# A change to a kernel

A Trainium2 kernel in raw Bass. Each change is traced through the code before it is run; then its result is given, and at the end why.

## The inputs

The reference program's inputs, by name, type and shape:

~~~text
x: float32 [128, 128, 512]
adj: bool [128, 128, 128]
L0_gnn_map_w: float32 [512, 512]
L0_gnn_map_b: float32 [512]
L0_gnn_q_w: float32 [512, 512]
L0_gnn_q_b: float32 [512]
L0_gnn_k_w: float32 [512, 512]
L0_gnn_k_b: float32 [512]
L0_gnn_gcn_map_w: float32 [512, 512]
L0_gnn_gcn_map_b: float32 [512]
L0_gnn_gcn_W: float32 [64, 64]
L1_gnn_Wq: float32 [512, 256]
L1_gnn_Wk: float32 [512, 256]
L1_gnn_Wv: float32 [512, 256]
L1_gnn_Wo: float32 [256, 512]
L1_gnn_bo: float32 [512]
~~~

## The kernel

This version passes the check below. Parts that the changes do not touch are left out, as marked.

~~~python
import math
from contextlib import ExitStack
import concourse.bass as bass
from concourse import mybir
F32 = mybir.dt.float32
U32 = mybir.dt.uint32
BF16 = mybir.dt.bfloat16
F16 = mybir.dt.float16
U8 = mybir.dt.uint8
ALU = mybir.AluOpType
ACT = mybir.ActivationFunctionType
AX_X = mybir.AxisListType.X
AX_XY = mybir.AxisListType.XY
RED = bass.bass_isa.ReduceOp
P = 128
# ... lines 16 to 18 left out
M, M_OUT, V, V_OUT, Q, K, LQ, LK, WO, LV, LV_OUT = range(11)
SCALED = 11
BLOCKED = 1e30
# ... lines 22 to 32 left out
UNITS = (
    (("s1a", -4), ("s1b", -4), ("m01", 2), ("m23", 2), ("wo", -5), ("va", 2), ("lv", -4), ("vb", 3)),
    (("q01", 1), ("o1e", -5), ("q23", 1), ("o1o", -4), ("norm", 1), ("unused", B_MAX), ("k01", 1), ("lq", -3), ("k23", 1), ("nt", 1),
     ("lk", -3), ("wo", -5)),
)
# ... lines 38 to 61 stand in the diff
    units = {}
    def __init__(self, n, i, graphs):
        self.n, self.i, self.graphs = n, i, graphs
        self.late = n >= graphs - LATE
        self.odd = n % 2
    def at(self, f):
        if self.i is None:
            return f(self.n)
        rate = f(self.n + UNROLL) - f(self.n)
        assert f(self.n) > 0 or rate == 0
        return f(self.n) + self.i * rate if rate else f(self.n)
# ... lines 73 to 76 left out
    def unit(self, name, back=0):
        return self.units[self.n - back, name]
FIRST_SLOT = -6
FIRST_MIXED = 0
# ... lines 81 to 84 left out
        return
    engine.wait_ge(sem, count)
def settle(engine, sem, loop):
# ... lines 88 to 97 stand in the diff
    H = D // gcn_W.shape[0]
    DK = D // H
    C = D // P
    INNER = Wq.shape[1]
# ... lines 102 to 107 left out
    Slot.units = place_units(B)
    with ExitStack() as ctx:
        def sb(name, shape, dt=F32):
            return ctx.enter_context(nc.sbuf_tensor(name, shape, dt))
        def sem(name):
            return ctx.enter_context(nc.semaphore(name))
        w_m = [sb(f"w_m_{s}", [P, C, D], F16) for s in ("hi", "lo")]
        w_q = [sb(f"w_q_{s}", [P, C, D], F16) for s in ("hi", "lo")]
        w_k = [sb(f"w_k_{s}", [P, C, D], F16) for s in ("hi", "lo")]
        w_v = [sb(f"w_v_{s}", [P, C, D], F16) for s in ("hi", "lo")]
        w_lq = [sb(f"w_lq_{s}", [P, C, INNER], F16) for s in ("hi", "lo")]
        w_lk = [sb(f"w_lk_{s}", [P, C, INNER], F16) for s in ("hi", "lo")]
# ... lines 120 to 160 left out
        h1_hl = sb("h1_hl", [P, 2, 2, D], F16)
# ... lines 162 to 168 left out
        q_sb, k_sb = qk_sb[:, 0], qk_sb[:, 1]
        q_hl, k_hl = qk_hl[:, 0], qk_hl[:, 1]
# ... lines 171 to 193 left out
        lq_hl = sb("lq_hl", [P, 2, C1, 2 * P], F16)
        lk_hl = sb("lk_hl", [P, 2, C1, 2 * P], F16)
# ... lines 196 to 215 left out
        norm = sb("norm", [P, 2 * H])
# ... lines 217 to 224 left out
        s_ps = ctx.enter_context(nc.psum_tensor("s_ps", [P, 2, 4, P], F32))
        c_ps = ctx.enter_context(nc.psum_tensor("c_ps", [P, 2, 4 * P], F32))
        unit_ps = ctx.enter_context(nc.psum_tensor("unit_ps", [P, BANKS, 4 * P], F32))
# ... lines 228 to 247 left out
        lw_done = sem("lw_done")
        x_in = [sem(f"x_in{i}") for i in range(2)]
        a_in = [sem(f"a_in{i}") for i in range(4)]
# ... lines 251 to 256 stand in the diff
        o1_in = [sem(f"o1_in{i}") for i in range(2)]
        y_out = [sem(f"y_out{i}") for i in range(2)]
        unit_full = sem("unit_full")
        unit_out = [sem(f"unit_out{i}") for i in range(BANKS)]
        s_full = sem("s_full")
# ... lines 262 to 283 left out
        e_hi = sem("e_hi")
        e_lo = sem("e_lo")
# ... lines 286 to 293 left out
        q_hi = sem("q_hi")
        q_lo = sem("q_lo")
        k_hi = sem("k_hi")
# ... lines 297 to 328 left out
        PREP = ([("turn_m", c) for c in range(C)] + [("turn_gcn", 0), ("top_m", 0), ("top_m", 1)]
# ... lines 330 to 335 left out
        def prep_at(kind, part=0):
            full = PREP.index((kind, part)) + 1
# ... lines 338 to 346 left out
        def _(sp):
# ... lines 348 to 369 left out
            def turn_o1(s):
                if s.has(-5):
                    sp.wait_ge(o1_lo, s.at(lambda t: t - 5 + 1))
                    settle(sp, settled_sp, s.i)
                    if s.has(-7):
                        sp.wait_ge(unit_full, s.unit("wo", back=2).full)
# ... lines 376 to 379 left out
            def turn_h1(s):
                if s.has(-2):
                    sp.wait_ge(h1_lo, s.at(lambda t: t - 2 + 1))
                    settle(sp, settled_sp, s.i)
                    back = 3 if s.odd else 2
                    if s.has(-4 - back):
# ... lines 386 to 392 stand in the diff
                    settle(sp, settled_sp, s.i)
                    if s.has(-behind - 2):
                        sp.wait_ge(unit_full, s.unit("o1e" if behind == 4 else "o1o", back=1).full)
# ... lines 396 to 399 left out
            def turn_e(s, part, ready):
                if s.has(0):
                    sp.wait_ge(ready, s.at(lambda t: t + 1))
                    settle(sp, settled_sp, s.i)
                    wait(sp, av_full, s.at(lambda t: t if t != B - 1 else t - 1))
                    settle(sp, settled_sp, s.i)
                    sp.dma_start_transpose(ec_of(s)[:, part], e_hl_of(s)[:, part].rearrange("p h n -> p (h n)")).then_inc(
                        et_last if s.n == B - 1 else et_in, 16)
# ... lines 408 to 414 left out
            def load_residual(s):
                if s.has(0):
                    wait(sp, x1_done, s.at(lambda t: t - 1))
                    settle(sp, settled_sp, s.i)
                    sp.dma_start(xres[:, s.n % 2, :], x[s.graph(0)]).then_inc(xres_in[s.n % 2], 16)
            def store(s):
                if s.has(-5):
                    u = s.unit("wo")
                    sp.wait_ge(unit_out[u.bank], u.before + 1)
                    settle(sp, settled_sp, s.i)
                    sp.dma_start(out[s.graph(-5)], ybuf[:, s.n % 2, :]).then_inc(y_out[s.n % 2], 16)
            def turn_x(s):
                for a in range(2):
                    if s.has(3 + a):
                        sp.wait_ge(h_lo, s.at(lambda t: t + 3 + a + 1))
                        settle(sp, settled_sp, s.i)
                        if s.has(0):
                            sp.wait_ge(unit_full, s.unit("vb", back=3).full)
# ... lines 433 to 442 left out
            def slot(s):
# ... lines 444 to 453 left out
                else:
# ... lines 455 to 460 left out
                    turn_e(s, 1, e_lo)
                    store(s)
                    turn_p1(s, 3)
            load_x(Slot(-5, None, B))
            load_columns(st_map, map_w, map_in)
            load_first_weights()
            first = Slot(-3, None, B)
            turn_x(first)
            load_adj(first)
            load_x(first)
            load_other_weights()
# ... lines 472 to 501 stand in the diff
            store(e)
            turn_o1(g)
            store(f)
            store(g)
            for i in range(2):
                sp.wait_ge(y_out[i], 16 * (B // 2))
        @block.gpsimd
        def _(pool):
# ... lines 510 to 538 left out
            def h1_lower(s):
                if s.has(-2):
                    pool.wait_ge(h1_hi, s.at(lambda t: t - 2 + 1))
                    a = s.n % 2
                    nc.gpsimd.tensor_tensor(h1_hl[:, a, 1, :], h1_sb[:, a, :], h1_hl[:, a, 0, :],
                                            ALU.subtract).then_inc(h1_lo, 1)
            def result_base(s, a=0):
                if s.has(a - 5):
                    wait(pool, y_out[(s.n + a) % 2], s.at(lambda t: 16 * ((t + a - 5) // 2)))
                    nc.gpsimd.tensor_tensor(ybuf[:, (s.n + a) % 2, :], x1[:, (s.n + a - 5) % 8, :], bias_o[:, :],
                                            ALU.add).then_inc(y_base, 1)
            def o1_lower(s, behind):
                if s.has(-behind):
                    pool.wait_ge(o1_hi, s.at(lambda t: t - behind + 1))
                    b = (s.n - behind) % 2
                    nc.gpsimd.tensor_tensor(o_hl[:, b, 1, :], o1_sb[:, b, :], o_hl[:, b, 0, :], ALU.subtract).then_inc(o1_lo, 1)
            def p1_lower(s, behind):
                if s.has(-behind):
                    pool.wait_ge(p1_hi, s.at(lambda t: t - behind + 1))
                    b = (s.n - behind) % 2
                    nc.gpsimd.tensor_tensor(p1_hl[:, b, 1], p1_sb[:, b], p1_hl[:, b, 0], ALU.subtract).then_inc(p1_lo, 1)
            def e_lower(s):
                if s.has(0):
                    pool.wait_ge(e_hi, s.at(lambda t: t + 1))
                    nc.gpsimd.tensor_tensor(e_hl[:, 1], e_sb[:, :, :], e_hl[:, 0], ALU.subtract).then_inc(e_lo, 1)
# ... lines 564 to 576 left out
            def q_lower(s, half):
                if s.has(1):
                    pool.wait_ge(q_hi, s.at(lambda t: t + 1 + half + 1))
# ... lines 580 to 586 stand in the diff
                    wait(pool, x1_done, s.at(lambda t: t - 2))
# ... lines 588 to 593 stand in the diff
                        pool.wait_ge(unit_out[u.bank], u.before + 1)
                    settle(pool, settled_pool, s.i)
                    nc.gpsimd.tensor_scalar(block1[:, s.n % 4, :], adj_in[:, s.n % 4, :], -1.0, BLOCKED, ALU.add,
                                            ALU.mult).then_inc(blocked1, 1)
            def squares_last(s):
                if s.has(1):
                    pool.wait_ge(sq_rest_done, s.at(lambda t: (t + 1) // 2 + 1))
                    nc.gpsimd.tensor_tensor(sq_parts[2], sq_rest[:, :, :], sq_parts[1], ALU.subtract).then_inc(sq_last_done, 1)
            def norm_rows(s):
                if s.has(1):
                    u = s.unit("norm")
                    pool.wait_ge(unit_out[u.bank], u.before + 1)
                    nc.gpsimd.tensor_tensor(norm[:, :], sq_sum[:, :], plus_half[:, :], ALU.pow).then_inc(norm_done, 1)
                    if s.has(-1):
                        pool.wait_ge(unit_full, s.unit("nt", back=2).full)
# ... lines 609 to 621 left out
            def norm_l1(s):
# ... lines 623 to 643 left out
                    pool.wait_ge(ln0_step, before + 3)
                    nc.gpsimd.tensor_tensor(shift0[:, :], nm0[:, :], rstd0[:, :], ALU.mult).then_inc(ln0_step, 1)
            def slot(s):
# ... lines 647 to 653 stand in the diff
                    norm_rows(s)
                    q_lower(s, 1)
                    e_lower(s)
                    result_base(s)
                    norm_l1(s)
                    o1_lower(s, 4)
# ... lines 660 to 666 stand in the diff
                    m_lower(s)
                    p1_lower(s, 3)
                    norm_l1(s)
                    norm_l0(s)
            norm_l0(Slot(-4, None, B))
            x_lower(Slot(-3, None, B))
# ... lines 673 to 675 left out
            early, before_0 = Slot(-2, None, B), Slot(-1, None, B)
            norm_l0(early)
            m_lower(early)
# ... lines 679 to 719 stand in the diff
            def exp_rows(e, neg, heads, done, sums=None):
                for h in range(heads):
                    if sums is None:
# ... lines 723 to 727 left out
            def scores_exp(s):
                if s.has(0):
                    wait(act, den_done, s.at(lambda t: t - 1))
                    act.wait_ge(mx_done, s.at(lambda t: t + 1))
                    nc.scalar.activation(neg_mx[:, :], mx[:, :], ACT.Copy, bias=LOG_EXP_SCALE, scale=-SCALE).then_inc(neg_mx_done, 1)
                    act.wait_ge(neg_mx_done, s.at(lambda t: t + 1))
                    exp_rows(e_of(s), neg_mx[:, :], H, e_done, row_sum[:, s.n % 2, :])
            def l1_exp(s, behind):
# ... lines 736 to 742 left out
                    wait(act, p1_in[b], s.at(lambda t: 16 * ((t - behind) // 2)))
                    nc.scalar.activation(p1_hl[:, b, 0], p1_sb[:, b], ACT.Copy).then_inc(p1_hi, 1)
# ... lines 745 to 751 stand in the diff
                if s.has(ahead):
                    u = s.unit(name)
                    act.wait_ge(unit_out[u.bank], u.before + 1)
                    wait(act, av_full, s.at(lambda t: t + ahead - 3))
                    nc.scalar.activation(v_sb[:, 0, (s.n + ahead) % 4, :, 0:DK],
                                         v_rows_sb[:, s.n % 2 + ahead - 2, :].rearrange("p (h d) -> p h d", h=H),
                                         ACT.Copy).then_inc(v_hi, 1)
            def lv_upper(s):
                if s.has(-4):
                    u = s.unit("lv")
                    act.wait_ge(unit_full, u.full)
                    if s.has(-7):
                        act.wait_ge(unit_full, s.unit("o1o", back=3).full)
# ... lines 765 to 768 left out
            def h1_rows(s):
                if s.has(-1):
                    a = (s.n - 1) % 2
                    act.wait_ge(ln1_step, s.at(lambda t: 4 * t))
                    wait(act, h1_lo, s.at(lambda t: t - 2))
                    nc.scalar.activation(h1_sb[:, a, :], x1[:, (s.n - 1) % 8, :], ACT.Relu, bias=shift1[:, 0:1],
                                         scale=rstd1[:, 0:1]).then_inc(h1_done, 1)
            def h1_upper(s):
                if s.has(-1):
                    a = (s.n - 1) % 2
                    act.wait_ge(h1_done, s.at(lambda t: t))
                    wait(act, h1_in, s.at(lambda t: 16 * (t - 2)))
                    nc.scalar.activation(h1_hl[:, a, 0, :], h1_sb[:, a, :], ACT.Copy).then_inc(h1_hi, 1)
# ... lines 782 to 792 left out
            def o1_upper(s, behind):
                if s.has(-behind):
                    u = s.unit("o1e" if behind == 5 else "o1o")
                    act.wait_ge(unit_out[u.bank], u.before + 1)
                    b = (s.n - behind) % 2
                    wait(act, o1_in[b], s.at(lambda t: 16 * ((t - behind) // 2)))
                    nc.scalar.activation(o_hl[:, b, 0, :], o1_sb[:, b, :], ACT.Copy).then_inc(o1_hi, 1)
            def qk_upper(s, name, src, dst, half, done):
                if s.has(1):
                    u = s.unit(f"{name}{2 * half}{2 * half + 1}")
                    act.wait_ge(unit_out[u.bank], u.before + 1)
                    wait(act, s_full, s.at(lambda t: t + 1))
                    c = slice(2 * half, 2 * half + 2)
                    nc.scalar.activation(dst[:, 0, c, :], src[:, c, :], ACT.Copy).then_inc(done, 1)
            def squares(s):
                if s.has(2):
                    u = s.unit("m23")
                    act.wait_ge(unit_out[u.bank], u.before + 1)
                    if s.has(0):
                        act.wait_ge(unit_full, s.unit("norm", back=1).full)
                    nc.scalar.activation(sq_t[:, :, :], m_sb[:, :, :], ACT.Square).then_inc(squared, 1)
            def m_upper(s):
                if s.has(2):
                    b = (s.n + 2) // 2 % 2
                    u = s.unit("m23")
                    act.wait_ge(unit_out[u.bank], u.before + 1)
                    wait(act, c_full, s.at(lambda t: t))
                    nc.scalar.activation(m_hl[:, b, 0], m_sb[:, :, :], ACT.Copy).then_inc(m_hi, 1)
            def lqk_upper(s, name, dst, k):
                if s.has(-3):
                    u = s.unit(name)
                    act.wait_ge(unit_full, u.full)
                    if s.has(-5):
                        act.wait_ge(unit_full, s.unit("s1b", back=1).full)
                    nc.scalar.activation(dst[:, 0].rearrange("p c n -> p (c n)"), unit_ps[:, u.bank, :], ACT.Copy,
                                         scale=unscale[:, k:k + 1]).then_inc(lqk_hi, 1)
# ... lines 829 to 857 left out
            def split_upper(kind, dst, c, k, scaled):
                ps, _, _, full = prep_at(kind, c)
                act.wait_ge(scale_done, scaled)
                act.wait_ge(prep_full, full)
# ... lines 862 to 868 left out
            early, before_0 = Slot(-2, None, B), Slot(-1, None, B)
# ... lines 870 to 893 left out
            for c in range(3):
                split_upper("turn_k", w_k, c, K, 4)
            qk_upper(before_0, "q", q_sb, q_hl, 0, q_hi)
            split_upper("turn_k", w_k, 3, K, 4)
# ... lines 898 to 901 left out
            qk_upper(before_0, "q", q_sb, q_hl, 1, q_hi)
            v_upper(early, "va", 2)
            v_upper(early, "vb", 3)
            qk_upper(before_0, "k", k_sb, k_hl, 0, k_hi)
# ... lines 906 to 939 stand in the diff
        def _(dve):
            def scores_mask(s):
                if s.has(0):
# ... lines 943 to 953 stand in the diff
            def gate(s):
                if s.has(0):
# ... lines 956 to 961 left out
            def e_lower(s):
                if s.has(0):
                    dve.wait_ge(e_hi, s.at(lambda t: t + 1))
                    nc.vector.tensor_tensor(e_hl_of(s)[:, 1], e_of(s), e_hl_of(s)[:, 0], ALU.subtract).then_inc(e_lo, 1)
            def l1_mask(s, behind):
                if s.has(-behind):
                    b = (s.n - behind) % 2
                    u = s.unit("s1a" if behind == 4 else "s1b")
                    dve.wait_ge(unit_full, s.unit("s1b").full)
# ... lines 971 to 973 left out
                    nc.vector.tensor_tensor(
# ... lines 975 to 977 left out
                        ALU.add).then_inc(unit_out[u.bank], 1)
            def l1_max(s, behind):
                if s.has(-behind):
                    b = (s.n - behind) % 2
                    u = s.unit("s1a" if behind == 4 else "s1b")
                    dve.wait_ge(unit_out[u.bank], u.before + 1)
                    wait(dve, neg_lmx_done, s.at(lambda t: t - behind - 1))
                    nc.vector.tensor_reduce(lmx[:, b, :], p1_sb[:, b], AX_X, ALU.max).then_inc(lmx_done, 1)
            def features(s, name, dst, c0, factor, bias):
                u = s.unit(name)
                dve.wait_ge(unit_full, u.full)
                nc.vector.scalar_tensor_tensor(
                    out=dst[:, c0:c0 + 2, :], in0=unit_ps[:, u.bank, :].rearrange("p (c n) -> p c n", c=2), scalar=factor,
                    in1=bias[:, c0:c0 + 2].unsqueeze(2).broadcast_to([P, 2, 2 * P]), op0=ALU.mult,
                    op1=ALU.add).then_inc(unit_out[u.bank], 1)
# ... lines 993 to 997 left out
            def q_features(s, half):
                if s.has(1):
                    wait(dve, q_lo, s.at(lambda t: t + 1 - 1 + half))
                    features(s, f"q{2 * half}{2 * half + 1}", q_sb, 2 * half, qk_factor[:, 0:1], col_qb)
            def k_features(s, half):
                if s.has(1):
                    features(s, f"k{2 * half}{2 * half + 1}", k_sb, 2 * half, qk_factor[:, 1:2], col_kb)
            def k_lower(s, half):
                if s.has(1):
                    dve.wait_ge(k_hi, s.at(lambda t: t + 1 + half + 1))
                    c = slice(2 * half, 2 * half + 2)
                    nc.vector.tensor_tensor(k_hl[:, 1, c, :], k_sb[:, c, :], k_hl[:, 0, c, :], ALU.subtract).then_inc(k_lo, 1)
            def v_features(s, name, a):
                if s.has(2 + a):
                    u = s.unit(name)
                    dve.wait_ge(unit_full, u.full)
                    wait(dve, v_lo, s.at(lambda t: t + a + 1))
                    nc.vector.scalar_tensor_tensor(out=v_rows_sb[:, a, :], in0=unit_ps[:, u.bank, :], scalar=v_scale[:, 0:1],
                                                   in1=bias_v[:, :], op0=ALU.mult, op1=ALU.add).then_inc(unit_out[u.bank], 1)
            def lv_lower(s):
                if s.has(-4):
# ... lines 1019 to 1021 left out
                    nc.vector.scalar_tensor_tensor(
# ... lines 1023 to 1025 left out
                        op1=ALU.subtract).then_inc(unit_out[u.bank], 1)
            def lqk_lower(s, name, dst, k, n):
                if s.has(-3):
                    u = s.unit(name)
                    dve.wait_ge(lqk_hi, s.at(lambda t: t - 3 + n + 1))
                    nc.vector.scalar_tensor_tensor(
                        out=dst[:, 1].rearrange("p c n -> p (c n)"), in0=unit_ps[:, u.bank, :], scalar=unscale[:, k:k + 1],
                        in1=dst[:, 0].rearrange("p c n -> p (c n)"), op0=ALU.mult,
                        op1=ALU.subtract).then_inc(unit_out[u.bank], 1)
# ... lines 1035 to 1044 left out
            def o1_rows(s, behind):
                if s.has(-behind):
                    u = s.unit("o1e" if behind == 5 else "o1o")
                    dve.wait_ge(unit_full, u.full)
# ... lines 1049 to 1053 left out
                    nc.vector.tensor_tensor(
                        o1_sb[:, (s.n - behind) % 2, :].rearrange("p (h d) -> p h d", h=H1), o1[:, :, 0:DH],
                        inverse.unsqueeze(2).broadcast_to([P, H1, DH]), ALU.mult).then_inc(unit_out[u.bank], 1)
            def norm_sums(s):
                if s.has(1):
                    u = s.unit("norm")
                    dve.wait_ge(unit_full, u.full)
                    wait(dve, norm_done, s.at(lambda t: (t + 1) // 2))
                    nc.vector.tensor_scalar(sq_sum[:, :], unit_ps[:, u.bank, 0:2 * H], least_norm[:, 0:1],
                                            THRESHOLD, ALU.max, ALU.mult).then_inc(unit_out[u.bank], 1)
# ... lines 1064 to 1067 left out
            def threshold_rows(s):
                if s.has(1):
                    u = s.unit("nt")
                    dve.wait_ge(unit_full, u.full)
                    wait(dve, c_full, s.at(lambda t: t + 1))
                    nc.vector.tensor_copy(norm_t[:, :], unit_ps[:, u.bank, 0:P])
                    nc.vector.tensor_tensor(norm_r[:, :, :, :].rearrange("p g c n -> p (g c) n"),
                                            unit_ps[:, u.bank, P:2 * P].unsqueeze(1).broadcast_to([P, 2 * C, P]),
                                            norm_mask[:, :].unsqueeze(2).broadcast_to([P, 2 * C, P]),
                                            ALU.mult).then_inc(unit_out[u.bank], 1)
            def attended(s):
# ... lines 1079 to 1101 left out
            def x1_stats(s):
# ... lines 1103 to 1110 left out
            def result(s):
                if s.has(-5):
                    u = s.unit("wo")
                    dve.wait_ge(unit_full, u.full)
                    dve.wait_ge(y_base, s.at(lambda t: t - 4))
                    nc.vector.scalar_tensor_tensor(out=ybuf[:, s.n % 2, :], in0=unit_ps[:, u.bank, :], scalar=y_scale[:, 0:1],
                                                   in1=ybuf[:, s.n % 2, :], op0=ALU.mult,
                                                   op1=ALU.add).then_inc(unit_out[u.bank], 1)
# ... lines 1119 to 1166 left out
            def peaks(kind, n, k):
                ps, _, _, full = prep_at(kind, 0)
                dve.wait_ge(prep_full, full)
                nc.vector.tensor_reduce(peak[0:n, k:k + 1], ps[0:n, 0:P], AX_X, ALU.max).then_inc(peak_done, 1)
            def tops(kind):
                ps, out, _, full = prep_at(kind, 1)
                dve.wait_ge(prep_full, full)
# ... lines 1174 to 1189 left out
            def root_powers(cols, given, step):
                nc.vector.tensor_scalar(limit[:, cols], given, SQUARE_MIN, None, ALU.max).then_inc(limit_step, 1)
# ... lines 1192 to 1196 left out
            def scale_m():
# ... lines 1198 to 1203 left out
                dve.sem_inc(scale_done, 1)
                dve.sem_inc(out, 1)
# ... lines 1206 to 1213 left out
            def scale_v():
# ... lines 1215 to 1217 left out
                dve.sem_inc(out, 1)
# ... lines 1219 to 1234 left out
                dve.sem_inc(scale_done, 1)
            def scale_q():
                top, out = tops("top_q")
                root_powers(slice(Q, Q + 1), top[:, 0:1], 24)
                scales(slice(Q, Q + 1), 27)
                dve.sem_inc(out, 1)
# ... lines 1241 to 1243 left out
                dve.sem_inc(scale_done, 1)
            def scale_k():
# ... lines 1246 to 1248 left out
                dve.sem_inc(out, 1)
# ... lines 1250 to 1252 left out
                dve.sem_inc(scale_done, 1)
            def tops_l():
# ... lines 1255 to 1257 left out
                dve.sem_inc(out, 1)
            def scale_l():
# ... lines 1260 to 1272 left out
                dve.sem_inc(scale_done, 1)
# ... lines 1274 to 1285 left out
            early, before_0 = Slot(-2, None, B), Slot(-1, None, B)
# ... lines 1287 to 1292 left out
            ps, out, _, full = prep_at("turn_gcn")
            dve.wait_ge(prep_full, full)
            nc.vector.tensor_copy(gcn_bd_t[:, :], ps[:, 0:P]).then_inc(out, 1)
            peaks("top_m", C + 1, 0)
# ... lines 1297 to 1302 left out
            for c in range(C):
                split_lower("turn_m", w_m, c, M, 0)
                if c == 1:
# ... lines 1306 to 1314 stand in the diff
            scale_q()
            split_lower("make_v", w_v, 3, V, C)
            square_rest(early)
            ps, out, _, full = prep_at("bias_v")
            dve.wait_ge(prep_full, full)
# ... lines 1320 to 1322 left out
            peaks("top_k", 1, 3)
            for c in range(3):
                split_lower("turn_q", w_q, c, Q, 2 * C)
# ... lines 1326 to 1331 left out
            q_features(before_0, 0)
            split_lower("turn_k", w_k, 3, K, 3 * C)
            q_features(before_0, 1)
            norm_sums(before_0)
            k_features(before_0, 0)
            peaks("top_l", 4, 4)
            k_lower(before_0, 0)
            tops_l()
            k_features(before_0, 1)
            k_lower(before_0, 1)
            dve.wait_ge(ones_in, ONES)
# ... lines 1343 to 1391 stand in the diff
        def _(pe):
            pe.wait_ge(consts, 7)
            def start_prep(kind, c=0):
# ... lines 1395 to 1407 left out
            def gather_top(kind, first, n):
                nc.tensor.transpose(start_prep(kind, 0)[0:n, 0:P], largest[:, first:first + n], ident[:, :]).then_inc(prep_full, 1)
# ... lines 1410 to 1425 left out
            def start_unit(s, name):
                u = s.unit(name)
                wait(pe, unit_out[u.bank], u.before)
                if u.last and u.last[1] == "s1a":
                    both = s.units[u.last[0], "s1b"]
                    pe.wait_ge(unit_out[both.bank], both.before + 1)
                return unit_ps[:, u.bank]
# ... lines 1433 to 1447 left out
            def row_pairs(outs, mv, st, cols, last=True):
                for c in range(len(outs[0])):
                    for n, (a, b) in enumerate(((0, 0), (0, 1), (1, 0))):
                        for half in range(2):
                            r = slice(half * DK, (half + 1) * DK)
                            ins = nc.tensor.matmul(outs[half][c], st[r, a, c, cols], mv[r, b, c, cols],
                                                   start=n == 0 and (last or c == 0), stop=last and n == 2)
                return ins
            def columns(g):
                return slice(g * P, (g + 1) * P)
            def scores(s):
# ... lines 1459 to 1464 stand in the diff
            def cosines(s):
                if s.has(0):
                    wait(pe, ec_done, s.at(lambda t: t))
                    parts = m_hl[:, s.n // 2 % 2]
                    row_pairs([[c_ps[:, a, c * P:(c + 1) * P] for c in range(C)] for a in range(2)], parts, parts,
                              columns(s.n % 2), last=False)
                    u = s.unit("nt", back=1 + s.n % 2)
                    pe.wait_ge(unit_out[u.bank], u.before + 1)
# ... lines 1473 to 1477 left out
            def l1_scores(s):
                if s.has(-4):
                    u = s.unit("lk", back=1)
                    pe.wait_ge(unit_out[u.bank], u.before + 1)
                    banks = [start_unit(s, "s1a"), start_unit(s, "s1b")]
# ... lines 1483 to 1486 left out
            def weighted_sums(s):
                if s.has(-1):
                    pe.wait_ge(et_last if s.n == B else et_in, 32 if s.n == B else s.at(lambda t: 32 * t))
# ... lines 1490 to 1498 left out
            def norms(s):
# ... lines 1500 to 1509 left out
            def turn_norms(s):
                if s.has(1):
                    pe.wait_ge(norm_split, s.at(lambda t: 2 * ((t + 1) // 2 + 1)))
                    ps = start_unit(s, "nt")
                    nc.tensor.matmul(ps[:, 0:P], norm_parts[:, 0:P], ident16[:, :], start=True, stop=True)
                    nc.tensor.matmul(ps[:, P:2 * P], norm_parts[:, 2 * H:2 * H + P], ident16[:, :], start=True,
                                     stop=True).then_inc(unit_full, 1)
            def l1_sums(s, behind):
                if s.has(-behind):
                    g = s.n - behind
                    pe.wait_ge(p1_in[g % 2], s.at(lambda t: 16 * ((t - behind) // 2 + 1)))
                    if behind == 5:
                        u = s.unit("lv", back=1)
                        pe.wait_ge(unit_out[u.bank], u.before + 1)
# ... lines 1524 to 1530 left out
            def output(s):
                if s.has(-5):
                    b = (s.n - 5) % 2
                    pe.wait_ge(o1_in[b], s.at(lambda t: 16 * ((t - 5) // 2 + 1)))
                    ps = start_unit(s, "wo")
                    rows(ps, w_o, o_t[:, b]).then_inc(unit_full, 1)
# ... lines 1537 to 1540 left out
            def qk_part(s, name, w, half):
# ... lines 1542 to 1555 left out
            def l1_values(s):
                if s.has(-4):
                    ps = start_unit(s, "lv")
                    for a in range(2):
                        ins = rows(ps[:, a * INNER:(a + 1) * INNER], w_lv, h1_t[:, (s.n - 4) // 2 % 2, a])
# ... lines 1561 to 1567 stand in the diff
                    pe.wait_ge(lw_done, len(st_l))
                scores(s)
                cosines(s)
                if s.odd:
                    qk_part(s, "q", w_q, 0)
                    l1_sums(s, 5)
                    qk_part(s, "q", w_q, 1)
                    weighted_sums(s)
                    l1_sums(s, 4)
                    norms(s)
                    qk_part(s, "k", w_k, 0)
# ... lines 1579 to 1592 left out
            early, before_0 = Slot(-2, None, B), Slot(-1, None, B)
# ... lines 1594 to 1626 left out
            qk_part(before_0, "q", w_q, 0)
            turn("turn_k", st_k, 3)
            qk_part(before_0, "q", w_q, 1)
            norms(before_0)
            evicted("turn_k")
            qk_part(before_0, "k", w_k, 0)
            pe.wait_ge(square_sum, 2 + len(st_l))
            gather_top("top_l", L_FIRST, 4)
            qk_part(before_0, "k", w_k, 1)
            spread_top("top_l", 4, 4)
            pe.wait_ge(ones_in, ONES)
# ... lines 1638 to 1672 stand in the diff
    import numpy as np
    import concourse.bacc as bacc
    from concourse.bass_utils import run_bass_kernel_spmd
# ... lines 1676 to 1688 left out
~~~

## The check

Each version is built for the chip and then run in the instruction-level simulator with its race detector on. The run must end, and the outputs must be finite and agree with the reference within bounds. A version can fail by a data race, a semaphore race, a deadlock, NaN or inf, wrong values, a read of memory that it has not written, or a refusal by the build. The simulator fills memory that was never written with NaN and refuses most reads of bytes that still belong to an earlier tile.

## Change 1, to the kernel above

~~~diff
--- before.py
+++ after.py
@@ -38,24 +38,26 @@
 BANKS = 4
 PREP_BANKS = 4
 LATE = 2
+WRITTEN_OUT = 3
 LATE_UNITS = (
-    (-2, "s1a"), (-2, "s1b"), (-2, "wo"), (-2, "lv"), (-1, "lq"), (-1, "lk"), (0, "lv"), (-1, "o1e"), (0, "s1a"), (0, "s1b"),
-    (-1, "o1o"), (1, "lq"), (1, "lk"), (-1, "wo"), (2, "s1a"), (2, "s1b"), (1, "o1e"), (1, "o1o"), (0, "wo"), (2, "lv"),
-    (1, "wo"), (3, "o1e"), (2, "wo"), (3, "o1o"), (3, "wo"), (4, "wo"),
+    (-3, "q01"), (-3, "o1e"), (-3, "q23"), (-3, "o1o"), (-3, "norm"), (-3, "k01"), (-3, "k23"), (-3, "nt"), (-3, "wo"),
+    (-1, "last_a"), (-1, "last_b"), (-3, "lq"), (-3, "lk"), (-2, "lv"), (-2, "s1a"), (-2, "s1b"), (-2, "wo"), (-1, "lq"), (-1, "lk"),
+    (0, "lv"), (-1, "o1e"), (-1, "o1o"), (0, "s1a"), (0, "s1b"), (1, "lq"), (1, "lk"), (1, "unused"), (-1, "wo"), (2, "s1a"),
+    (2, "s1b"), (2, "lv"), (0, "wo"), (1, "o1e"), (1, "o1o"), (3, "o1e"), (1, "wo"), (3, "o1o"), (2, "wo"), (3, "wo"), (4, "wo"),
 )
 class Unit:
     def __init__(self, bank, before, full, last):
         self.bank, self.before, self.full, self.last = bank, before, full, last
 def place_units(graphs):
-    order = [(u, what, 0 <= u + ahead < graphs) for u in range(FIRST_SLOT, graphs - LATE) for what, ahead in UNITS[u % 2]]
-    order += [(graphs + u, what, True) for u, what in LATE_UNITS]
+    order = [(u, what, 0 <= u + ahead < graphs) for u in range(FIRST_SLOT, graphs - WRITTEN_OUT) for what, ahead in UNITS[u % 2]]
+    order += [(graphs + u, what, what != "unused") for u, what in LATE_UNITS]
     units, used, last, full = {}, [0] * BANKS, [None] * BANKS, 0
     for place, (u, what, there) in enumerate(order):
         bank = place % BANKS
         units[u, what] = Unit(bank, used[bank], full + 1, last[bank])
         if there:
             used[bank] += 1
-            full += 1
+            full += not what.startswith("last")
             last[bank] = (u, what)
     return units
 class Slot:
@@ -88,10 +90,10 @@
     if loop is not None:
         engine.sem_inc(sem, 1)
 def over_slots(engine, graphs, body):
-    for n in range(FIRST_MIXED, graphs - LATE):
+    for n in range(FIRST_MIXED, graphs - WRITTEN_OUT):
         body(Slot(n, None, graphs))
 def late_slots(graphs):
-    return [Slot(n, None, graphs) for n in range(graphs - LATE, graphs + 5)]
+    return [Slot(n, None, graphs) for n in range(graphs - WRITTEN_OUT, graphs + 5)]
 def build(nc, x, adj, map_w, map_b, q_w, q_b, k_w, k_b, gcn_map_w, gcn_map_b, gcn_W, Wq, Wk, Wv, Wo, bo, out):
     B, S, D = x.shape
     assert S == P and B % UNROLL == 0
@@ -251,6 +253,7 @@
         xres_in = [sem(f"xres_in{i}") for i in range(2)]
         h_in = sem("h_in")
         h1_in = sem("h1_in")
+        h1_last = sem("h1_last")
         et_in = sem("et_in")
         et_last = sem("et_last")
         p1_in = [sem(f"p1_in{i}") for i in range(2)]
@@ -386,7 +389,8 @@
                         sp.wait_ge(unit_full, s.unit("lv", back=back).full)
                     settle(sp, settled_sp, s.i)
                     sp.dma_start_transpose(h1_t[:, (s.n - 2) // 2 % 2, s.n % 2].rearrange("p s c n -> p (s c) n"),
-                                           h1_hl[:, s.n % 2].rearrange("p s n -> p (s n)")).then_inc(h1_in, 16)
+                                           h1_hl[:, s.n % 2].rearrange("p s n -> p (s n)")).then_inc(
+                        h1_last if s.n >= B else h1_in, 16)
             def turn_p1(s, behind):
                 if s.has(-behind):
                     sp.wait_ge(p1_lo, s.at(lambda t: t - behind + 1))
@@ -472,30 +476,36 @@
             for n in (-2, -1):
                 slot(Slot(n, None, B))
             over_slots(sp, B, slot)
-            a, b, c, d, e, f, g = late_slots(B)
+            z, a, b, c, d, e, f, g = late_slots(B)
+            turn_h1(z)
+            load_residual(z)
+            turn_o1(z)
+            turn_e(z, 0, e_hi)
+            turn_e(z, 1, e_lo)
             turn_o1(a)
             turn_h1(a)
             load_residual(a)
+            store(z)
             turn_e(a, 0, e_hi)
             turn_e(a, 1, e_lo)
-            turn_h1(b)
-            store(a)
             load_residual(b)
             turn_e(b, 0, e_hi)
             turn_e(b, 1, e_lo)
+            turn_h1(b)
+            turn_h1(c)
             turn_p1(a, 4)
+            turn_h1(d)
             turn_p1(a, 3)
-            turn_h1(c)
-            turn_h1(d)
+            store(a)
             turn_o1(b)
+            turn_o1(c)
             turn_p1(c, 4)
             turn_p1(c, 3)
-            turn_o1(c)
             store(b)
             turn_p1(e, 4)
+            turn_p1(e, 3)
+            store(c)
             turn_o1(d)
-            store(c)
-            turn_p1(e, 3)
             turn_o1(e)
             store(d)
             turn_o1(f)
@@ -580,7 +590,7 @@
                     c = slice(2 * half, 2 * half + 2)
                     nc.gpsimd.tensor_tensor(q_hl[:, 1, c, :], q_sb[:, c, :], q_hl[:, 0, c, :],
                                             ALU.subtract).then_inc(q_lo, 1)
-            def keep_and_block(s):
+            def keep_row(s):
                 if s.has(1):
                     r = (s.n + 1) % 4
                     pool.wait_ge(a_in[r], s.at(lambda t: 16 * ((t + 1) // 4 + 1)))
@@ -588,6 +598,7 @@
                     settle(pool, settled_pool, s.i)
                     nc.gpsimd.tensor_scalar(keep[:, r:r + 1], adj_in[:, r, 0:1], v_unkept[:, :], v_unscale[:, 0:1], ALU.mult,
                                             ALU.add).then_inc(kept, 1)
+            def block_mask(s):
                 if s.has(0):
                     if s.has(-4):
                         u = s.unit("s1b", back=1) if s.odd else s.unit("s1a")
@@ -647,7 +658,8 @@
                 if s.odd:
                     h1_lower(s)
                     squares_last(s)
-                    keep_and_block(s)
+                    keep_row(s)
+                    block_mask(s)
                     x_lower(s)
                     o1_lower(s, 5)
                     q_lower(s, 0)
@@ -660,7 +672,8 @@
                 else:
                     h1_lower(s)
                     v_lower(s)
-                    keep_and_block(s)
+                    keep_row(s)
+                    block_mask(s)
                     result_base(s)
                     p1_lower(s, 4)
                     e_lower(s)
@@ -679,41 +692,55 @@
             squares_last(before_0)
             x_lower(before_0)
             pool.wait_ge(scale_done, 2)
-            keep_and_block(before_0)
+            keep_row(before_0)
             q_lower(before_0, 0)
             norm_rows(before_0)
             q_lower(before_0, 1)
             pool.wait_ge(bo_in, 16)
             over_slots(pool, B, slot)
-            a, b, c, d, e, f, g = late_slots(B)
+            z, a, b, c, d, e, f, g = late_slots(B)
+            h1_lower(z)
+            squares_last(z)
+            keep_row(z)
+            block_mask(z)
+            o1_lower(z, 5)
+            q_lower(z, 0)
+            norm_rows(z)
+            q_lower(z, 1)
+            e_lower(z)
+            result_base(z)
+            norm_l1(z)
+            o1_lower(z, 4)
             h1_lower(a)
             v_lower(a)
+            keep_row(a)
+            e_lower(a)
             norm_l1(a)
             h1_lower(b)
-            keep_and_block(a)
             result_base(a)
-            result_base(b)
-            keep_and_block(b)
-            p1_lower(a, 4)
-            p1_lower(a, 3)
             norm_l1(b)
             h1_lower(c)
+            p1_lower(a, 4)
             norm_l1(c)
             h1_lower(d)
+            p1_lower(a, 3)
+            result_base(b)
+            block_mask(a)
+            block_mask(b)
             o1_lower(b, 5)
+            o1_lower(b, 4)
+            p1_lower(c, 4)
+            p1_lower(c, 3)
             result_base(c)
-            p1_lower(c, 4)
-            o1_lower(b, 4)
-            p1_lower(c, 3)
             p1_lower(e, 4)
+            p1_lower(e, 3)
             o1_lower(d, 5)
-            p1_lower(e, 3)
             result_base(d)
             o1_lower(d, 4)
             result_base(e)
             o1_lower(f, 5)
+            o1_lower(f, 4)
             result_base(f)
-            o1_lower(f, 4)
             result_base(g)
         @block.scalar
         def _(act):
@@ -745,7 +772,7 @@
             def e_upper(s):
                 if s.has(0):
                     act.wait_ge(ec_done, s.at(lambda t: t + 1))
-                    if not s.late or s.n == B - 2:
+                    if s.n != B - 1:
                         wait(act, et_in, s.at(lambda t: 32 * t))
                     nc.scalar.activation(e_hl_of(s)[:, 0], e_of(s)[:, :, :], ACT.Copy).then_inc(e_hi, 1)
             def v_upper(s, name, ahead):
@@ -906,34 +933,46 @@
             qk_upper(before_0, "k", k_sb, k_hl, 1, k_hi)
             act.wait_ge(ones_in, ONES)
             over_slots(act, B, slot)
-            a, b, c, d, e, f, g = late_slots(B)
+            z, a, b, c, d, e, f, g = late_slots(B)
+            scores_exp(z)
+            o1_upper(z, 5)
+            qk_upper(z, "q", q_sb, q_hl, 0, q_hi)
+            qk_upper(z, "q", q_sb, q_hl, 1, q_hi)
+            e_upper(z)
+            o1_upper(z, 4)
+            qk_upper(z, "k", k_sb, k_hl, 0, k_hi)
+            qk_upper(z, "k", k_sb, k_hl, 1, k_hi)
+            h1_rows(z)
+            h1_upper(z)
             scores_exp(a)
+            lqk_upper(z, "lq", lq_hl, LQ)
+            e_upper(a)
+            scores_exp(b)
+            lqk_upper(z, "lk", lk_hl, LK)
+            e_upper(b)
             h1_rows(a)
             h1_upper(a)
-            e_upper(a)
             lv_upper(a)
-            scores_exp(b)
-            e_upper(b)
             l1_exp(a, 4)
+            h1_rows(b)
+            h1_upper(b)
             l1_exp(a, 3)
+            h1_rows(c)
+            h1_upper(c)
             lqk_upper(b, "lq", lq_hl, LQ)
             lqk_upper(b, "lk", lk_hl, LK)
-            h1_rows(b)
-            h1_upper(b)
             lv_upper(c)
-            h1_rows(c)
-            h1_upper(c)
             o1_upper(b, 5)
+            o1_upper(b, 4)
             l1_exp(c, 4)
-            o1_upper(b, 4)
             l1_exp(c, 3)
             lqk_upper(d, "lq", lq_hl, LQ)
             lqk_upper(d, "lk", lk_hl, LK)
             l1_exp(e, 4)
+            l1_exp(e, 3)
+            lv_upper(e)
             o1_upper(d, 5)
-            l1_exp(e, 3)
             o1_upper(d, 4)
-            lv_upper(e)
             o1_upper(f, 5)
             o1_upper(f, 4)
         @block.vector
@@ -943,11 +982,19 @@
                     dve.wait_ge(a_in[s.n % 4], s.at(lambda t: 16 * (t // 4 + 1)))
                     dve.wait_ge(s_full, s.at(lambda t: t + 1))
                     wait(dve, e_lo, s.at(lambda t: t if t != B - 1 else t - 1))
+                    if s.n == B - 1:
+                        first, second = s.unit("last_a"), s.unit("last_b")
+                        given = unit_ps[:, first.bank:first.bank + 2, :].rearrange("p a (b n) -> p (a b) n", n=P)
+                    else:
+                        given = s_ps[:, :, :, :].rearrange("p a b n -> p (a b) n")
                     nc.vector.scalar_tensor_tensor(
                         out=e_of(s), in0=adj_in[:, s.n % 4, :].unsqueeze(1).broadcast_to([P, H, P]),
-                        scalar=-BLOCKED, in1=s_ps[:, :, :, :].rearrange("p a b n -> p (a b) n"), op0=ALU.mult,
+                        scalar=-BLOCKED, in1=given, op0=ALU.mult,
                         op1=ALU.add).then_inc(masked, 1)
                     dve.wait_ge(masked, s.at(lambda t: t + 1))
+                    if s.n == B - 1:
+                        dve.sem_inc(unit_out[first.bank], 1)
+                        dve.sem_inc(unit_out[second.bank], 1)
                     if s.late:
                         wait(dve, neg_mx_done, s.at(lambda t: t))
                     nc.vector.tensor_reduce(mx[:, :], e_of(s), AX_X, ALU.max).then_inc(mx_done, 1)
@@ -1306,9 +1353,9 @@
                     peaks("top_v", 3, 1)
             scale_m_out()
             scale_v()
-            peaks("top_q", 1, 2)
             for c in range(3):
                 split_lower("make_v", w_v, c, V, C)
+            peaks("top_q", 1, 2)
             m_features(early, 0)
             x_stats(early)
             m_features(early, 1)
@@ -1343,49 +1390,66 @@
             threshold_rows(before_0)
             dve.wait_ge(ones_in, ONES)
             over_slots(dve, B, slot)
-            a, b, c, d, e, f, g = late_slots(B)
+            z, a, b, c, d, e, f, g = late_slots(B)
+            scores_mask(z)
+            q_features(z, 0)
+            o1_rows(z, 5)
+            q_features(z, 1)
+            gate(z)
+            o1_rows(z, 4)
+            norm_sums(z)
+            attended(z)
+            k_features(z, 0)
+            x1_stats(z)
+            k_lower(z, 0)
+            k_features(z, 1)
+            k_lower(z, 1)
+            threshold_rows(z)
             scores_mask(a)
+            result(z)
+            scores_mask(b)
+            gate(a)
             attended(a)
             x1_stats(a)
-            scores_mask(b)
-            gate(a)
-            l1_mask(a, 4)
-            l1_max(a, 4)
-            e_lower(a)
-            l1_mask(a, 3)
-            l1_max(a, 3)
-            result(a)
-            lv_lower(a)
+            lqk_lower(z, "lq", lq_hl, LQ, 0)
             gate(b)
+            lqk_lower(z, "lk", lk_hl, LK, 1)
+            dve.wait_ge(e_lo, B - 1)
             e_lower(b)
             attended(b)
             x1_stats(b)
+            lv_lower(a)
+            l1_mask(a, 4)
+            l1_max(a, 4)
+            l1_mask(a, 3)
             attended(c)
             x1_stats(c)
+            l1_max(a, 3)
+            result(a)
             lqk_lower(b, "lq", lq_hl, LQ, 0)
             lqk_lower(b, "lk", lk_hl, LK, 1)
+            o1_rows(b, 5)
             lv_lower(c)
-            o1_rows(b, 5)
+            o1_rows(b, 4)
             l1_mask(c, 4)
             l1_max(c, 4)
-            o1_rows(b, 4)
             l1_mask(c, 3)
             l1_max(c, 3)
             lqk_lower(d, "lq", lq_hl, LQ, 0)
             lqk_lower(d, "lk", lk_hl, LK, 1)
+            result(b)
             l1_mask(e, 4)
             l1_max(e, 4)
             l1_mask(e, 3)
             l1_max(e, 3)
-            result(b)
+            result(c)
+            lv_lower(e)
             o1_rows(d, 5)
-            result(c)
             o1_rows(d, 4)
-            lv_lower(e)
             result(d)
             o1_rows(f, 5)
+            o1_rows(f, 4)
             result(e)
-            o1_rows(f, 4)
             result(f)
             result(g)
         @block.tensor
@@ -1459,6 +1523,11 @@
                 if s.has(0):
                     pe.wait_ge(k_lo, s.at(lambda t: 2 * (t // 2 + 1)))
                     pe.wait_ge(q_lo, s.at(lambda t: 2 * (t // 2 + 1)))
+                    if s.n == B - 1:
+                        banks = [start_unit(s, "last_a"), start_unit(s, "last_b")]
+                        row_pairs([[banks[a][:, c * P:(c + 1) * P] for c in range(C)] for a in range(2)], k_hl, q_hl,
+                                  columns(s.n % 2)).then_inc(s_full, 1)
+                        return
                     wait(pe, x1_done, s.at(lambda t: t - 1))
                     row_pairs([[s_ps[:, a, c, :] for c in range(C)] for a in range(2)], k_hl, q_hl,
                               columns(s.n % 2)).then_inc(s_full, 1)
@@ -1561,7 +1630,10 @@
                     ins.then_inc(unit_full, 1)
             def lqk_part(s, name, w):
                 if s.has(-3):
-                    pe.wait_ge(h1_in, s.at(lambda t: 16 * (t - 1)))
+                    if s.n >= B:
+                        pe.wait_ge(h1_last, 32)
+                    else:
+                        pe.wait_ge(h1_in, s.at(lambda t: 16 * (t - 1)))
                     features(s, name, w, 0, h1_t[:, (s.n - 3) // 2 % 2])
             def slot(s):
                 if s.n == 3:
@@ -1638,35 +1710,49 @@
             turn_norms(before_0)
             pe.wait_ge(prep_out[0], len(SMALL))
             over_slots(pe, B, slot)
-            a, b, c, d, e, f, g = late_slots(B)
+            z, a, b, c, d, e, f, g = late_slots(B)
+            scores(z)
+            cosines(z)
+            qk_part(z, "q", w_q, 0)
+            l1_sums(z, 5)
+            qk_part(z, "q", w_q, 1)
+            weighted_sums(z)
+            l1_sums(z, 4)
+            norms(z)
+            qk_part(z, "k", w_k, 0)
+            qk_part(z, "k", w_k, 1)
+            turn_norms(z)
+            output(z)
             scores(a)
             cosines(a)
+            scores(b)
+            weighted_sums(a)
+            lqk_part(z, "lq", w_lq)
+            lqk_part(z, "lk", w_lk)
+            cosines(b)
+            l1_values(a)
             l1_scores(a)
-            weighted_sums(a)
+            weighted_sums(b)
             output(a)
-            scores(b)
-            l1_values(a)
-            cosines(b)
-            weighted_sums(b)
+            weighted_sums(c)
             lqk_part(b, "lq", w_lq)
             lqk_part(b, "lk", w_lk)
-            weighted_sums(c)
             l1_values(c)
             l1_sums(b, 5)
+            l1_sums(b, 4)
             l1_scores(c)
-            l1_sums(b, 4)
             lqk_part(d, "lq", w_lq)
             lqk_part(d, "lk", w_lk)
             output(b)
             l1_scores(e)
+            l1_values(e)
+            output(c)
             l1_sums(d, 5)
             l1_sums(d, 4)
-            output(c)
-            l1_values(e)
+            l1_sums(f, 5)
             output(d)
-            l1_sums(f, 5)
+            l1_sums(f, 4)
             output(e)
-            l1_sums(f, 4)
             output(f)
             output(g)
 def kernel(**inputs):
~~~

### Trace

1. Hunks in order.
 - `LATE_UNITS`, `place_units`: a third slot is written out. There are new units `last_a`, `last_b` and a late `unused`; a `last` unit takes a bank but no `unit_full` count.
 - `over_slots`, `late_slots`: the loop ends at B-4; z=B-3, a=B-2, b=B-1, c=B, up to g=B+4.
 - `h1_last`: `turn_h1` increments it for `s.n >= B`, and `h1_in` otherwise.
 - SP list: z added, transposes reordered.
 - Pool: `keep_and_block` split into `keep_row` and `block_mask`; list reordered.
 - Act: `e_upper` waits on `et_in` for all but B-1; `h1_upper` and `lqk_upper` reordered.
 - DVE: `scores_mask` for B-1 reads two unit banks and increments `unit_out`; `peaks("top_q")` moved; list reordered.
 - PE: `scores` for B-1 writes unit banks; `lqk_part` waits on `h1_last` from B on; list reordered.

2. Bank placement. Slots -6..B-4 hold B/2+2 even slots of 8 units and B/2+1 odd slots of 12, so 10B+28 places. With B even this is 0 mod 4, so the late list starts at bank 0. It goes q01 0, o1e 1, q23 2, o1o 3, norm 0, k01 1, k23 2, nt 3, wo 0, last_a 1, last_b 2, lq 3, lk 0, lv 1, s1a 2, s1b 3. `unit_ps[:, first.bank:first.bank + 2]` is banks 1 and 2, adjacent. Later s1 pairs fall on (2,3), (2,3) and (0,1). PSUM as one DVE input beside SBUF `adj_in` is legal.

3. `full` against PE order. PE issues q01, o1e, q23, o1o, norm, k01, k23, nt, wo(z), then lq, lk(z), lv(a), s1a, s1b, wo(a), lq, lk(b), lv(c), o1e, o1o(b), s1(c), lq, lk(d), wo(b), s1(e), lv(e), wo(c), o1e, o1o(d), o1e(f), wo(d), o1o(f), wo(e), wo(f), wo(g). The table agrees entry for entry, with `unused` skipping bank 2. The counts hold.

4. Are the `last` banks released? `dve.sem_inc(unit_out[first.bank], 1)` follows `dve.wait_ge(masked, ...)`, which is met when the reading instruction completes. lv(a) in bank 1 and s1a(a) in bank 2 wait through `start_unit`. The dropped `x1_done` wait guarded the `s_ps` path, which B-1 no longer uses. No fault is visible here.

5. Deadlock among the new lists? `scores_mask(b)` needs `scores(b)`, issued before `weighted_sums(a)`, and `e_lo` at B-2 from `e_lower(z)`. `gate(a)` needs `cosines(a)` and `scores_exp(a)`, both earlier. `lqk_part(z)` needs nt and wo of z evicted by `threshold_rows(z)` and `result(z)`, both before `gate(a)`. `cosines(b)` then precedes `gate(b)`. `e_lower(b)` on DVE follows `dve.wait_ge(e_lo, B - 1)`, so Pool's increment comes first. `turn_h1(c)` needs `h1_upper(b)`, after `l1_exp(a, 4)`, whose mask and max follow `attended(b)`. No cycle appears in the printed lines.

6. Pool split. `block_mask` of graph n reads `adj_in` that `keep_row` of n-1 awaited through `a_in`; graph B-1 is covered by `keep_row(a)`. `before_0` never blocked anything, since n=-1 fails `s.has(0)`. This closes.

7. `peaks("top_q")` after three `make_v` splits: the PE and PREP order deciding this is left out.

8. `h1_in` totals. Graphs 0..B-3 increment it, B-2 transposes. `turn_h1(c)` and `turn_h1(d)` put 32 on `h1_last`. `lqk_part(b)` waits 16(B-2), the full total; `lqk_part(d)` waits for 32. Those two are sound. `h1_upper(c)` also waits 16(B-2), sound.

9. Does `lqk_part(z)` have an unambiguous wait? It waits `16 * (t - 1)` = 16(B-4), meaning graphs up to B-5; `turn_h1(z)` is graph B-5. `turn_h1(a)`, graph B-4, increments the same `h1_in`. Is that one held until `lqk_part(z)` has passed? Its waits are `h1_lo` at B-3, and `unit_full` of lv at B-4, an earlier unit. `h1_lo` comes from `h1_lower(a)`, which follows `h1_upper(z)`.
 In the new Act list `h1_upper(z)` stands before `lqk_upper(z, "lq", ...)`, and its own wait is `16 * (t - 2)` = 16(B-5). So it does not require graph B-5's transpose to be complete. On PE, `lqk_part(z)` now comes after `scores(b)` and `weighted_sums(a)`, while SP issues `turn_h1(a)` soon after `turn_e(z, 1, e_lo)`.

10. Could the SP waits in between order it? They are `x1_done`, `o1_lo`, `unit_full` of earlier wo units, `e_hi`, `e_lo` and `av_full` at B-3. None depends on completion of graph B-5's h1 transpose. `weighted_sums(a)` waits `et_in` for transposes issued later than `turn_h1(z)` on the same SP queue. The Trainium skill's DMA page says completion is not FIFO per issuing engine, and that with two DMAs in flight sharing a semaphore a count can be filled by the later one's early increments.

11. Was this ordered before? The removed late list had `lqk_upper(b, ...)` ahead of `h1_upper(b)`, so the following transpose could only be issued once the PE wait was met. For b, the new code pays for swapping that order with `h1_last`. For z the same swap is made with no second semaphore. The loop's own Act order is left out.

12. More places of the same kind. `h1_upper(b)` waits 16(B-3), graphs up to B-4, while `turn_h1(b)` (graph B-3) is released by `h1_upper(a)`, which needs only 16(B-4). Graphs B-4 and B-3 may be in flight together, and the wait guards overwriting `h1_hl[:, 0]`, which graph B-4 reads. `h1_upper(z)` at 16(B-5) has the same shape against `turn_h1(z)`.

13. Weighing. Banks, counts and lists close as far as printed. The `h1_in` wait of `lqk_part(z)` may be ambiguous, with no printed line ordering the later transpose behind it. A race on `h1_t` would be its consequence, but the semaphore is where it would be met first. The doubt is whether the detector takes transposes on one queue as ordered. The forecast is a semaphore race on `h1_in`.

Verdict before the run: it fails with a semaphore race (chance of passing: 39 in 100).

### Result

The version passed the check. It also gave the right result on a Trainium2 chip.

## Why change 1 passed

A near version failed with a semaphore race:

~~~text
SemaphoreRace: DVE (I-24278) increments semaphore 176:e_lo from 127 to 128 and is not ordered after SP (I-3438)'s wait for it >= 127, which can be met by Pool (I-8398) (incremented it to 127) and also by this update: on hardware the wait may pass after either.
~~~

From that version to this one:

~~~diff
--- before.py
+++ after.py
@@ -254,4 +254,5 @@
         h_in = sem("h_in")
         h1_in = sem("h1_in")
+        h1_last = sem("h1_last")
         et_in = sem("et_in")
         et_last = sem("et_last")
@@ -389,5 +390,6 @@
                     settle(sp, settled_sp, s.i)
                     sp.dma_start_transpose(h1_t[:, (s.n - 2) // 2 % 2, s.n % 2].rearrange("p s c n -> p (s c) n"),
-                                           h1_hl[:, s.n % 2].rearrange("p s n -> p (s n)")).then_inc(h1_in, 16)
+                                           h1_hl[:, s.n % 2].rearrange("p s n -> p (s n)")).then_inc(
+                        h1_last if s.n >= B else h1_in, 16)
             def turn_p1(s, behind):
                 if s.has(-behind):
@@ -1413,4 +1415,5 @@
             gate(b)
             lqk_lower(z, "lk", lk_hl, LK, 1)
+            dve.wait_ge(e_lo, B - 1)
             e_lower(b)
             attended(b)
@@ -1628,5 +1631,8 @@
             def lqk_part(s, name, w):
                 if s.has(-3):
-                    pe.wait_ge(h1_in, s.at(lambda t: 16 * (t - 1)))
+                    if s.n >= B:
+                        pe.wait_ge(h1_last, 32)
+                    else:
+                        pe.wait_ge(h1_in, s.at(lambda t: 16 * (t - 1)))
                     features(s, name, w, 0, h1_t[:, (s.n - 3) // 2 % 2])
             def slot(s):
~~~

The easiest break was `e_lo`. Graphs B-3 and B-2 are lowered on Pool by `e_lower(z)` and `e_lower(a)`; graph B-1 is lowered on DVE by `e_lower(b)`. In the message DVE's update is 127 to 128, so B is 128, and SP's wait for 127 is `turn_e(a, 1, e_lo)`.

The near version ordered DVE's increment after neither Pool's 127th nor SP's wait, so either increment could meet that wait. `dve.wait_ge(e_lo, B - 1)` makes DVE increment only after Pool's. It orders the two increments, not SP's wait before DVE's, and the check accepted that. The deciding rule, from message and fix: a wait can be ambiguous when an increment that it does not count is ordered neither after the wait nor after the increments that it counts. In the old list both `e_lower(a)` and `e_lower(b)` stood on DVE's queue.

`h1_last` splits the last two transposes off: `lqk_part(b)` waits 16(B-2), the whole `h1_in` total, and `lqk_part(d)` waits 32. The message does not show that this split was needed; no run with the `e_lo` wait alone is shown.

The trace in hindsight. Step 9's facts hold, but its test was too strict: "Is that one held until `lqk_part(z)` has passed?" It assumed the later increment must follow the wait, and the run showed step 13's forecast on `h1_in` to be false. The added `dve.wait_ge(e_lo, B - 1)` orders increments only, which shows a weaker test. Step 10 then used the DMA page against both SP transposes.

No printed semaphore wait makes graph B-5's transpose land before graph B-4's is issued. Within one queue of one DMA engine a later packet's write comes after an earlier packet's read, but a later data write is not ordered there after an earlier write (a semaphore increment is), and nothing is ordered across engines; what let this pair pass is not shown. The skill page likewise denies FIFO completion. The passing version keeps this pair and step 12's. The correct chip run does not prove them ordered there.

Step 5 quoted the decisive DVE line but used it only against deadlock, and step 13 left it out. Step 11's "For z the same swap is made" was not shown, since the loop's own Act order is left out.

To carry over. When a late list moves one increment of a shared semaphore to another engine, check that each increment a wait does not count is ordered after that wait or after the increments it counts; `dve.wait_ge(e_lo, B - 1)` gives the second order. For DMAs sharing a semaphore, keep the checker's verdict apart from the skill page's warning on completion order.
